# Deferring the last normalisation step by one tile in the final block's drain on the vector engine

A Trainium2 kernel in raw Bass, reviewed for correctness before it was run.

## The reference

~~~python
import numpy as np
import jax
import jax.numpy as jnp
def _softmax(x, axis=-1):
    return jax.nn.softmax(x, axis=axis)
def _gelu(x):
    return jax.nn.gelu(x, approximate=True)
def _silu(x):
    return jax.nn.silu(x)
def _sigmoid(x):
    return jax.nn.sigmoid(x)
def _layernorm(x, axis=-1, eps=1e-05):
    m = jnp.mean(x, axis=axis, keepdims=True)
    v = jnp.var(x, axis=axis, keepdims=True)
    return (x - m) / jnp.sqrt(v + eps)
def _scatter_add(tgt, idx, src, axis=0):
    return tgt.at[idx].add(src)
def _segment_sum(src, seg, n):
    return jax.ops.segment_sum(src, seg, n)
kernel_name = 'mk_adaln_ffn_d1_seqx_r8_5d811b'
def setup_inputs(seed: int=0):
    np.random.seed(seed)
    _w = jnp.asarray
    def _rec_inputs():
        import jax
        import jax.numpy as jnp
        _rk = jax.random.key(seed)
        x = -7.109e-05 + 0.9999 * jax.random.normal(jax.random.fold_in(_rk, 1), (128, 32, 256), jnp.float32)
        _lenS = 32 - jax.random.randint(jax.random.fold_in(_rk, 7), (128,), 0, max(1, 32 // 4) + 1, jnp.int32)
        _lenS2 = 32 - jax.random.randint(jax.random.fold_in(_rk, 8), (128,), 0, max(1, 32 // 4) + 1, jnp.int32)
        itok_B_1_198 = jax.random.randint(jax.random.fold_in(_rk, 11), (128,), 1, 199, jnp.int32)
        return (x, itok_B_1_198)
    x, itok_B_1_198 = _rec_inputs()
    def _L0_cond_setup():
        import jax, jax.numpy as jnp
        import numpy as np
        B, C, T = (128, 32, 256)
        S, D = (200, 32)
        key = jax.random.key(seed)
        k1, k2, k3 = jax.random.split(key, 3)
        x = jax.random.normal(k1, (B, C, T), dtype=jnp.float32)
        conditions = jax.random.randint(k2, (B,), 0, S, dtype=jnp.int64)
        weights = jax.random.normal(k3, (S, C, D), dtype=jnp.float32) / jnp.sqrt(jnp.float32(C))
        return {'x': x, 'conditions': conditions, 'weights': weights}
    _L0_cond_all = _L0_cond_setup()
    _L0_cond_in = {k: v for k, v in _L0_cond_all.items() if k in ('weights',)}
    del _L0_cond_all
    def _L0_ffn_setup():
        import jax, jax.numpy as jnp
        import numpy as np
        HID = 256
        INTER = 1024
        NEXP = 8
        TOPK = 2
        EPS = 1e-05
        def _mock_fused_moe(x, selected_experts, routing_weights, expert_weight):
            y = jnp.einsum('bsh,hd->bsd', x, expert_weight)
            scale = routing_weights.sum(axis=-1, keepdims=True)
            return y * scale
        key = jax.random.key(seed)
        ks = jax.random.split(key, 6)
        s = lambda fan_in: 1.0 / np.sqrt(fan_in)
        return {'hidden_states': jax.random.normal(ks[0], (4, 512, HID), dtype=jnp.float32), 'gate_w': jax.random.uniform(ks[1], (HID, NEXP), jnp.float32, -s(HID), s(HID)), 'up_w': jax.random.uniform(ks[2], (HID, INTER), jnp.float32, -s(HID), s(HID)), 'down_w': jax.random.uniform(ks[3], (INTER, HID), jnp.float32, -s(INTER), s(INTER)), 'expert_weight': jax.random.normal(ks[4], (HID, HID), dtype=jnp.float32), 'ln_gamma': jnp.ones((HID,), jnp.float32), 'ln_beta': jnp.zeros((HID,), jnp.float32)}
    _L0_ffn_all = _L0_ffn_setup()
    _L0_ffn_in = {k: v for k, v in _L0_ffn_all.items() if k in ('gate_w', 'up_w', 'down_w', 'expert_weight', 'ln_gamma', 'ln_beta')}
    del _L0_ffn_all
    return {'x': x, 'itok_B_1_198': itok_B_1_198, 'L0_cond_weights': _L0_cond_in['weights'], 'L0_ffn_gate_w': _L0_ffn_in['gate_w'], 'L0_ffn_up_w': _L0_ffn_in['up_w'], 'L0_ffn_down_w': _L0_ffn_in['down_w'], 'L0_ffn_expert_weight': _L0_ffn_in['expert_weight'], 'L0_ffn_ln_gamma': _L0_ffn_in['ln_gamma'], 'L0_ffn_ln_beta': _L0_ffn_in['ln_beta']}
def reference(x, itok_B_1_198, L0_cond_weights, L0_ffn_gate_w, L0_ffn_up_w, L0_ffn_down_w, L0_ffn_expert_weight, L0_ffn_ln_gamma, L0_ffn_ln_beta):
    import jax
    import jax.numpy as jnp
    def _L0_cond_ref(x, conditions, weights):
        import jax, jax.numpy as jnp
        import numpy as np
        B, C, T = (128, 32, 256)
        S, D = (200, 32)
        w = weights[conditions]
        return jnp.einsum('bct,bcd->bdt', x, w)
    def _L0_ffn_ref(hidden_states, gate_w, up_w, down_w, expert_weight, ln_gamma, ln_beta):
        import jax, jax.numpy as jnp
        import numpy as np
        HID = 256
        INTER = 1024
        NEXP = 8
        TOPK = 2
        EPS = 1e-05
        def _mock_fused_moe(x, selected_experts, routing_weights, expert_weight):
            y = jnp.einsum('bsh,hd->bsd', x, expert_weight)
            scale = routing_weights.sum(axis=-1, keepdims=True)
            return y * scale
        residuals = hidden_states
        logits = jnp.einsum('bsh,he->bse', hidden_states, gate_w)
        routing_weights, selected_experts = jax.lax.top_k(logits, TOPK)
        h = jnp.einsum('bsh,hi->bsi', residuals, up_w)
        h = jnp.square(jax.nn.relu(h))
        shared_out = jnp.einsum('bsi,ih->bsh', h, down_w)
        moe_out = _mock_fused_moe(hidden_states, selected_experts, routing_weights, expert_weight)
        y = shared_out + moe_out
        mu = y.mean(axis=-1, keepdims=True)
        var = jnp.mean(jnp.square(y - mu), axis=-1, keepdims=True)
        return (y - mu) * jax.lax.rsqrt(var + EPS) * ln_gamma + ln_beta
    x = x + _L0_ffn_ref(_L0_cond_ref(x, itok_B_1_198, L0_cond_weights), L0_ffn_gate_w, L0_ffn_up_w, L0_ffn_down_w, L0_ffn_expert_weight, L0_ffn_ln_gamma, L0_ffn_ln_beta)
    return x
_drawn_inputs = setup_inputs
def setup_inputs(seed=0):
    import zlib
    import numpy as np
    out = dict(_drawn_inputs(seed))
    spreads = {'L0_ffn_ln_gamma': (1.0, 0.2), 'L0_ffn_ln_beta': (0.0, 0.1)}
    factors = {}
    for name, (base, spread) in spreads.items():
        noise = np.random.default_rng([zlib.crc32(name.encode()), seed]).standard_normal(out[name].shape)
        drawn = base * np.exp(spread * noise) if base else spread * noise
        out[name] = jnp.asarray(drawn.astype(out[name].dtype))
    for name, factor in factors.items():
        out[name] = (out[name] * factor).astype(out[name].dtype)
    return out
~~~

## The kernel before

This version passed the check below.

~~~python
from contextlib import ExitStack
import concourse.bass as bass
from concourse import mybir
P = 128
ROWS_B, C, T, D = 128, 32, 256, 32
INTER, NEXP = 1024, 8
EPS = 1e-5
Q = P // C
GROUPS = ROWS_B // Q
TILES = 4
BLOCKS = GROUPS // TILES
TOK = TILES * P
K = T // P
CH = INTER // P
EG = T + NEXP
UPB = 4
HALF = CH // 2
UP_PARTS = 2
UP_COLS = INTER // UP_PARTS
DOWN_PARTS = 4
DOWN_CH = CH // DOWN_PARTS
WARM = 26
def adaln_ffn(nc, x, cond, cond_w, gate_w, up_w, down_w, expert_w, gamma, beta, out):
    f32, f32r, i32, bf16 = mybir.dt.float32, mybir.dt.float32r, mybir.dt.int32, mybir.dt.bfloat16
    ALU, ACT = mybir.AluOpType, mybir.ActivationFunctionType
    x_rows = x.rearrange("b c t -> (b c) t").rearrange("(g p) t -> p g t", p=P)
    out_rows = out.rearrange("b c t -> (b c) t").rearrange("(g p) t -> p g t", p=P)
    up_rows = up_w.rearrange("(k p) i -> p k i", p=P)
    table = cond_w.rearrange("s c d -> s (c d)")
    ctx = ExitStack()
    with ctx:
        def sb(name, shape, dt=f32):
            return ctx.enter_context(nc.sbuf_tensor(name, shape, dt))
        def bank(name):
            return ctx.enter_context(nc.psum_tensor(name, [P, 512], f32))
        def sem(name):
            return ctx.enter_context(nc.semaphore(name))
        up_hi = sb("up_hi", [P, K, INTER], f32r)
        up_lo = sb("up_lo", [P, K, INTER], f32r)
        down_hl = sb("down_hl", [P, CH, 2, T], f32r)
        eg_hi = sb("eg_hi", [P, K, EG], f32r)
        eg_lo = sb("eg_lo", [P, K, EG], f32r)
        eg_raw = sb("eg_raw", [P, K, EG])
        gamma_b = sb("gamma_b", [P, T])
        beta_b = sb("beta_b", [P, T])
        x_sb = sb("x_sb", [P, GROUPS, T])
        wd = sb("wd", [P, GROUPS, P])
        cond_col = sb("cond_col", [P, 1], i32)
        warm = sb("warm", [P, 512], bf16)
        hid_hi = sb("hid_hi", [P, 2, K, TOK], f32r)
        hid_lo = sb("hid_lo", [P, 2, K, TOK], f32r)
        relu = sb("relu", [P, 2, TOK])
        square = sb("square", [P, 2, TOK])
        sq_hi = sb("sq_hi", [P, 2, CH, TOK], f32r)
        sq_lo = sb("sq_lo", [P, 2, CH, TOK], f32r)
        top8 = sb("top8", [P, 8])
        scale = sb("scale", [P, 2])
        moe = sb("moe", [P, 2, TILES, T])
        y_half = sb("y_half", [P, T])
        y = sb("y", [P, 2, T])
        stats = sb("stats", [P, 6])
        meanvar = sb("meanvar", [P, 2, 2])
        var_eps = sb("var_eps", [P, 2])
        minus_half = sb("minus_half", [P, 1])
        rstd = sb("rstd", [P, 2])
        result = sb("result", [P, 2, TILES, T])
        result_flat = result[:, :, :, :].rearrange("p a b t -> p (a b t)")
        up_raw = result_flat.rearrange("p (k i) -> p k i", k=K)
        down_raw = result_flat.rearrange("p (c t) -> p c t", c=CH)
        moe_flat = moe[:, :, :, :].rearrange("p a b t -> p (a b t)")
        w_first = moe_flat[0:TILES * Q, 0:C * D]
        w_all = moe_flat[:, C * D:2 * C * D]
        first_dram = nc.dram_tensor("w_first_by_batch", [TILES * Q, C * D], f32, kind="Internal").ap()
        all_dram = nc.dram_tensor("w_by_batch", [ROWS_B, C * D], f32, kind="Internal").ap()
        first_by_q = first_dram.rearrange("(g q) (c d) -> q c g d", q=Q, c=C)
        all_by_q = all_dram.rearrange("(g q) (c d) -> q c g d", q=Q, c=C)
        up_ps = [bank(f"up_ps{n}") for n in range(UPB)]
        hid_ps = bank("hid_ps")
        moe_ps = bank("moe_ps")
        down_ps = [bank(f"down_ps{n}") for n in range(2)]
        x_landed = [sem(f"x_landed{j}") for j in range(BLOCKS)]
        up_landed = [sem(f"up_landed{n}") for n in range(UP_PARTS)]
        cond_landed, down_landed, eg_landed, ln_landed = map(
            sem, ("cond_landed", "down_landed", "eg_landed", "ln_landed"))
        first_gathered, all_gathered, first_written, all_written = map(
            sem, ("first_gathered", "all_gathered", "first_written", "all_written"))
        wd_landed = [sem("wd_landed_block0"), sem("wd_landed_block1"), sem("wd_landed_rest")]
        result_moved = [sem("result_moved_even"), sem("result_moved_odd")]
        warm_ready, consts_ready = map(sem, ("warm_ready", "consts_ready"))
        wd_zeroed = [sem("wd_zeroed_block0"), sem("wd_zeroed_rest")]
        up_hi_ready, up_lo_ready, down_hi_ready, down_lo_ready, eg_hi_ready, eg_lo_ready = map(
            sem, ("up_hi_ready", "up_lo_ready", "down_hi_ready", "down_lo_ready", "eg_hi_ready", "eg_lo_ready"))
        hid_done, up_done, moe_done, down_done = map(sem, ("hid_done", "up_done", "moe_done", "down_done"))
        hid_hi_done, relu_done, sq_hi_done, moe_scaled = map(
            sem, ("hid_hi_done", "relu_done", "sq_hi_done", "moe_scaled"))
        hid_lo_done, square_done, top8_done, scale_done = map(
            sem, ("hid_lo_done", "square_done", "top8_done", "scale_done"))
        y_half_done, y_done, bn_done, stats_done, var_eps_done, centred, result_done = map(
            sem, ("y_half_done", "y_done", "bn_done", "stats_done", "var_eps_done", "centred", "result_done"))
        sq_lo_done, xb_done, rstd_done = map(sem, ("sq_lo_done", "xb_done", "rstd_done"))
        def wait(eng, s, count):
            if count > 0:
                eng.wait_ge(s, count)
        def groups(j):
            return slice(TILES * j, TILES * j + TILES)
        def up_cols(part):
            return slice(UP_COLS * part, UP_COLS * (part + 1))
        def down_chunks(part):
            return slice(DOWN_CH * part, DOWN_CH * (part + 1))
        def round_at(j):
            return (4, 6) if j == 0 else (2, 4)
        def round_bank(j, k):
            return moe_ps if j == 0 and k == 1 else hid_ps
        def last_tile(j, t):
            return j == BLOCKS - 1 and t == TILES - 1
        block = ctx.enter_context(nc.Block())
        @block.sync
        def _(sp):
            sp.dma_start(cond_col[:, :], cond.rearrange("(b o) -> b o", o=1)).then_inc(cond_landed, 16)
            sp.dma_start(x_sb[:, groups(0), :], x_rows[:, groups(0), :]).then_inc(x_landed[0], 16)
            sp.dma_start(up_raw[:, :, up_cols(0)], up_rows[:, :, up_cols(0)]).then_inc(up_landed[0], 16)
            sp.wait_ge(first_gathered, 16)
            sp.dma_start(first_dram, w_first).then_inc(first_written, 16)
            sp.dma_start(up_raw[:, :, up_cols(1)], up_rows[:, :, up_cols(1)]).then_inc(up_landed[1], 16)
            sp.wait_ge(wd_zeroed[0], 1)
            sp.wait_ge(first_written, 16)
            for q in range(Q):
                sp.dma_start(wd[C * q:C * q + C, groups(0), D * q:D * q + D], first_by_q[q]) \
                    .then_inc(wd_landed[0], 16)
            sp.dma_start(eg_raw[:, :, 0:T], expert_w.rearrange("(k p) h -> p k h", p=P)).then_inc(eg_landed, 16)
            sp.dma_start(eg_raw[:, :, T:EG], gate_w.rearrange("(k p) e -> p k e", p=P)).then_inc(eg_landed, 16)
            sp.wait_ge(all_gathered, 16)
            sp.dma_start(all_dram, w_all).then_inc(all_written, 16)
            sp.dma_start(x_sb[:, groups(1), :], x_rows[:, groups(1), :]).then_inc(x_landed[1], 16)
            sp.wait_ge(wd_zeroed[1], 1)
            sp.wait_ge(all_written, 16)
            for q in range(Q):
                sp.dma_start(wd[C * q:C * q + C, groups(1), D * q:D * q + D], all_by_q[q, :, groups(1), :]) \
                    .then_inc(wd_landed[1], 16)
            sp.wait_ge(up_lo_ready, UP_PARTS)
            sp.dma_start(down_raw[:, :, :], down_w.rearrange("(c p) h -> p c h", p=P)).then_inc(down_landed, 16)
            later = slice(2 * TILES, GROUPS)
            for q in range(Q):
                sp.dma_start(wd[C * q:C * q + C, later, D * q:D * q + D], all_by_q[q, :, later, :]) \
                    .then_inc(wd_landed[2], 16)
            sp.dma_start(beta_b[:, :], beta.rearrange("(o t) -> o t", o=1).to_broadcast([P, T])) \
                .then_inc(ln_landed, 16)
            sp.dma_start(gamma_b[:, :], gamma.rearrange("(o t) -> o t", o=1).to_broadcast([P, T])) \
                .then_inc(ln_landed, 16)
            for j in range(2, BLOCKS):
                sp.dma_start(x_sb[:, groups(j), :], x_rows[:, groups(j), :]).then_inc(x_landed[j], 16)
            for j in range(BLOCKS - 1):
                sp.wait_ge(result_done, TILES * j + TILES)
                sp.dma_start(out_rows[:, groups(j), :], result[:, j % 2, :, :]).then_inc(result_moved[j % 2], 16)
            for t in range(TILES):
                n = TILES * (BLOCKS - 1) + t
                sp.wait_ge(result_done, n + 1)
                sp.dma_start(out_rows[:, n:n + 1, :], result[:, 1, t:t + 1, :]).then_inc(result_moved[1], 16)
            sp.wait_ge(result_moved[0], 16 * (BLOCKS // 2))
            sp.wait_ge(result_moved[1], 16 * (BLOCKS // 2 - 1 + TILES))
        @block.tensor
        def _(pe):
            def conditioning(j, k):
                if k == 0:
                    pe.wait_ge(x_landed[j], 16)
                    pe.wait_ge(wd_landed[min(j, 2)], 16 * Q)
                if j > 0:
                    pe.wait_ge(hid_lo_done, K * j + k)
                for t in range(TILES):
                    g = TILES * j + t
                    mm = pe.matmul(round_bank(j, k)[:, P * t:P * t + P], x_sb[:, g, P * k:P * k + P], wd[:, g, :],
                                   start=True, stop=True)
                mm.then_inc(hid_done, 1)
            def up(j, c):
                if j == 0 and c % (CH // UP_PARTS) == 0:
                    pe.wait_ge(up_hi_ready, c // (CH // UP_PARTS) + 1)
                if c == 0:
                    pe.wait_ge(hid_hi_done, K * j + 1)
                wait(pe, square_done, CH * j + c - UPB + 1)
                dst, par = up_ps[c % UPB][:, :], j % 2
                def product(w, k, h, n):
                    return pe.matmul(dst, w[:, k, P * c:P * c + P], h[:, par, k, :], start=(n == 0),
                                     stop=(n == 3 * K - 1))
                product(up_hi, 0, hid_hi, 0)
                if j == 0 and c % (CH // UP_PARTS) == 0:
                    pe.wait_ge(up_lo_ready, c // (CH // UP_PARTS) + 1)
                product(up_lo, 0, hid_hi, 1)
                if c == 0:
                    pe.wait_ge(hid_hi_done, K * j + 2)
                product(up_hi, 1, hid_hi, 2)
                product(up_lo, 1, hid_hi, 3)
                if c == 0:
                    pe.wait_ge(hid_lo_done, K * j + 1)
                product(up_hi, 0, hid_lo, 4)
                if c == 0:
                    pe.wait_ge(hid_lo_done, K * j + 2)
                product(up_hi, 1, hid_lo, 5).then_inc(up_done, 1)
            def down(j, t, half):
                n = TILES * j + t
                if half == 0:
                    wait(pe, y_done, n - 1)
                if j == 0 and t == 0:
                    pe.wait_ge(down_hi_ready, DOWN_PARTS // 2 * (half + 1))
                    pe.wait_ge(down_lo_ready, DOWN_PARTS // 2 * (half + 1))
                if t == 0:
                    pe.wait_ge(sq_hi_done, CH * j + HALF * (half + 1))
                    pe.wait_ge(sq_lo_done, CH * j + HALF * (half + 1))
                dst, par = down_ps[t % 2], j % 2
                for c in range(HALF * half, HALF * half + HALF):
                    a_hi = sq_hi[:, par, c, P * t:P * t + P]
                    a_lo = sq_lo[:, par, c, P * t:P * t + P]
                    if last_tile(j, t):
                        pe.matmul(dst[:, 0:T], a_hi, down_hl[:, c, 0, :], start=(c == 0), stop=False)
                        pe.matmul(dst[:, 0:T], a_hi, down_hl[:, c, 1, :], start=False, stop=False)
                        mm = pe.matmul(dst[:, 0:T], a_lo, down_hl[:, c, 0, :], start=False, stop=(c == CH - 1))
                    else:
                        pe.matmul(dst[:, :], a_hi, down_hl[:, c, :, :].rearrange("p s t -> p (s t)"),
                                  start=(c == 0), stop=False)
                        mm = pe.matmul(dst[:, T:2 * T], a_lo, down_hl[:, c, 0, :], start=False, stop=(c == CH - 1))
                if half == 1:
                    mm.then_inc(down_done, 1)
            def experts(j, t):
                if j == 0 and t == 0:
                    pe.wait_ge(eg_hi_ready, 1)
                    pe.wait_ge(eg_lo_ready, 1)
                wait(pe, moe_scaled, TILES * j + t)
                dst, par = moe_ps[:, 0:EG], j % 2
                for k in range(K):
                    a_hi = hid_hi[:, par, k, P * t:P * t + P]
                    a_lo = hid_lo[:, par, k, P * t:P * t + P]
                    pe.matmul(dst, a_hi, eg_lo[:, k, :], start=(k == 0), stop=False)
                    pe.matmul(dst, a_lo, eg_hi[:, k, :], start=False, stop=False)
                    mm = pe.matmul(dst, a_hi, eg_hi[:, k, :], start=False, stop=(k == K - 1))
                mm.then_inc(moe_done, 1)
            pe.wait_ge(warm_ready, 1)
            for _ in range(WARM):
                pe.matmul(up_ps[0][:, :], warm[:, 0:P], warm[:, :], start=True, stop=True)
            conditioning(0, 0)
            conditioning(0, 1)
            for j in range(BLOCKS + 1):
                for c in range(CH):
                    if j < BLOCKS:
                        up(j, c)
                    if j > 0:
                        down(j - 1, c // 2, c % 2)
                    if j < BLOCKS and c % 2 == 1:
                        experts(j, c // 2)
                    if j + 1 < BLOCKS and c in round_at(j):
                        conditioning(j + 1, round_at(j).index(c))
        @block.scalar
        def _(act):
            def hidden(j, k):
                act.wait_ge(hid_done, K * j + k + 1)
                act.activation(hid_hi[:, j % 2, k, :], round_bank(j, k)[:, :], ACT.Copy).then_inc(hid_hi_done, 1)
            def scale_moe(j, t):
                n = TILES * j + t
                act.wait_ge(scale_done, n + 1)
                act.activation(moe[:, j % 2, t, :], moe_ps[:, 0:T], ACT.Copy, scale=scale[:, t % 2:t % 2 + 1]) \
                    .then_inc(moe_scaled, 1)
            def rectify(j, c):
                n = CH * j + c
                act.wait_ge(up_done, n + 1)
                wait(act, square_done, n - 1)
                act.activation(relu[:, c % 2, :], up_ps[c % UPB][:, :], ACT.Relu).then_inc(relu_done, 1)
                act.wait_ge(relu_done, n + 1)
                act.activation(sq_hi[:, j % 2, c, :], relu[:, c % 2, :], ACT.Square).then_inc(sq_hi_done, 1)
            def split_up(part):
                act.wait_ge(up_landed[part], 16)
                act.activation(up_hi[:, :, up_cols(part)], up_raw[:, :, up_cols(part)], ACT.Copy) \
                    .then_inc(up_hi_ready, 1)
            def split_down(part):
                if part == 0:
                    act.wait_ge(down_landed, 16)
                act.activation(down_hl[:, down_chunks(part), 0, :], down_raw[:, down_chunks(part), :], ACT.Copy) \
                    .then_inc(down_hi_ready, 1)
            split_up(0)
            split_up(1)
            act.wait_ge(eg_landed, 32)
            act.activation(eg_hi[:, :, :], eg_raw[:, :, :], ACT.Copy).then_inc(eg_hi_ready, 1)
            hidden(0, 0)
            hidden(0, 1)
            for j in range(BLOCKS):
                for c in range(CH):
                    if c % 2 == 0 and c > 0:
                        scale_moe(j, c // 2 - 1)
                    if c == 0 and j > 0:
                        scale_moe(j - 1, TILES - 1)
                    if j + 1 < BLOCKS and c - 1 in round_at(j):
                        hidden(j + 1, round_at(j).index(c - 1))
                    rectify(j, c)
                    if j == 0 and c >= CH - DOWN_PARTS:
                        split_down(c - (CH - DOWN_PARTS))
            scale_moe(BLOCKS - 1, TILES - 1)
        @block.vector
        def _(dve):
            def hidden(j, k):
                dve.wait_ge(hid_hi_done, K * j + k + 1)
                dve.tensor_tensor(hid_lo[:, j % 2, k, :], round_bank(j, k)[:, :],
                                  hid_hi[:, j % 2, k, :].bitcast(f32), ALU.subtract).then_inc(hid_lo_done, 1)
            def square_up(j, c):
                n = CH * j + c
                dve.wait_ge(relu_done, n + 1)
                wait(dve, sq_lo_done, n - 1)
                dve.scalar_tensor_tensor(square[:, c % 2, :], up_ps[c % UPB][:, :], 0.0, relu[:, c % 2, :],
                                         ALU.max, ALU.mult).then_inc(square_done, 1)
            def gate(j, t):
                n = TILES * j + t
                dve.wait_ge(moe_done, n + 1)
                dve.max(top8[:, :], moe_ps[:, T:EG]).then_inc(top8_done, 1)
                dve.wait_ge(top8_done, n + 1)
                wait(dve, moe_scaled, n - 1)
                dve.tensor_scalar(scale[:, t % 2:t % 2 + 1], top8[:, 0:1], top8[:, 1:2], None, ALU.add) \
                    .then_inc(scale_done, 1)
            def total(j, t):
                n = TILES * j + t
                dve.wait_ge(down_done, n + 1)
                dve.wait_ge(moe_scaled, n + 1)
                if last_tile(j, t):
                    dve.tensor_tensor(y[:, t % 2, :], down_ps[t % 2][:, 0:T], moe[:, j % 2, t, :], ALU.add) \
                        .then_inc(y_done, 1)
                else:
                    dve.tensor_tensor(y_half[:, :], down_ps[t % 2][:, T:2 * T], moe[:, j % 2, t, :], ALU.add) \
                        .then_inc(y_half_done, 1)
                    dve.wait_ge(y_half_done, n + 1)
                    dve.tensor_tensor(y[:, t % 2, :], down_ps[t % 2][:, 0:T], y_half[:, :], ALU.add) \
                        .then_inc(y_done, 1)
                dve.wait_ge(y_done, n + 1)
                dve.bn_stats(stats[:, :], y[:, t % 2, :]).then_inc(bn_done, 1)
            def moments(j, t):
                n = TILES * j + t
                dve.wait_ge(bn_done, n + 1)
                dve.bn_aggr(meanvar[:, t % 2, :], stats[:, :]).then_inc(stats_done, 1)
                dve.wait_ge(stats_done, n + 1)
                dve.tensor_scalar(var_eps[:, t % 2:t % 2 + 1], meanvar[:, t % 2, 1:2], EPS, None, ALU.add) \
                    .then_inc(var_eps_done, 1)
                dve.scalar_tensor_tensor(y[:, t % 2, :], y[:, t % 2, :], meanvar[:, t % 2, 0:1], gamma_b[:, :],
                                         ALU.subtract, ALU.mult).then_inc(centred, 1)
            def finish(j, t):
                n = TILES * j + t
                dve.wait_ge(centred, n + 1)
                dve.wait_ge(rstd_done, n + 1)
                if t == 0:
                    dve.wait_ge(xb_done, 2 * j + 2)
                    wait(dve, result_moved[j % 2], 16 * (j // 2))
                dve.scalar_tensor_tensor(result[:, j % 2, t, :], y[:, t % 2, :], rstd[:, t % 2:t % 2 + 1],
                                         x_sb[:, TILES * j + t, :], ALU.mult, ALU.add).then_inc(result_done, 1)
            def split_up(part):
                dve.wait_ge(up_hi_ready, part + 1)
                dve.tensor_tensor(up_lo[:, :, up_cols(part)], up_raw[:, :, up_cols(part)],
                                  up_hi[:, :, up_cols(part)].bitcast(f32), ALU.subtract).then_inc(up_lo_ready, 1)
            def split_down(part):
                dve.wait_ge(down_hi_ready, part + 1)
                dve.tensor_tensor(down_hl[:, down_chunks(part), 1, :], down_raw[:, down_chunks(part), :],
                                  down_hl[:, down_chunks(part), 0, :].bitcast(f32), ALU.subtract) \
                    .then_inc(down_lo_ready, 1)
            dve.memset(warm[:, :], 1.0).then_inc(warm_ready, 1)
            dve.memset(wd[:, groups(0), :], 0.0).then_inc(wd_zeroed[0], 1)
            split_up(0)
            split_up(1)
            dve.wait_ge(eg_hi_ready, 1)
            dve.tensor_tensor(eg_lo[:, :, :], eg_raw[:, :, :], eg_hi[:, :, :].bitcast(f32), ALU.subtract) \
                .then_inc(eg_lo_ready, 1)
            hidden(0, 0)
            hidden(0, 1)
            for j in range(BLOCKS + 1):
                for c in range(CH):
                    if j + 1 < BLOCKS and c - 1 in round_at(j):
                        hidden(j + 1, round_at(j).index(c - 1))
                    if j < BLOCKS:
                        square_up(j, c)
                    if j > 0 and c % 2 == 1:
                        if j == 1 and c == 1:
                            dve.wait_ge(ln_landed, 32)
                        total(j - 1, c // 2)
                    if j < BLOCKS and c % 2 == 1:
                        gate(j, c // 2)
                    if j > 0 and c % 2 == 1:
                        moments(j - 1, c // 2)
                        finish(j - 1, c // 2)
                    if j == 0 and c >= CH - DOWN_PARTS:
                        split_down(c - (CH - DOWN_PARTS))
        @block.gpsimd
        def _(pool):
            def split_square(j, c):
                n = CH * j + c
                pool.wait_ge(square_done, n + 1)
                pool.wait_ge(sq_hi_done, n + 1)
                pool.tensor_tensor(sq_lo[:, j % 2, c, :], square[:, c % 2, :], sq_hi[:, j % 2, c, :].bitcast(f32),
                                   ALU.subtract).then_inc(sq_lo_done, 1)
            def add_beta(j, half):
                pool.wait_ge(hid_done, K * j + K)
                if j == 0 and half == 0:
                    pool.wait_ge(ln_landed, 32)
                part = slice(TILES * j + 2 * half, TILES * j + 2 * half + 2)
                pool.tensor_tensor(x_sb[:, part, :], x_sb[:, part, :],
                                   beta_b[:, :].unsqueeze(1).to_broadcast([P, 2, T]), ALU.add).then_inc(xb_done, 1)
            def inverse_std(j, t):
                n = TILES * j + t
                pool.wait_ge(var_eps_done, n + 1)
                pool.tensor_tensor(rstd[:, t % 2:t % 2 + 1], var_eps[:, t % 2:t % 2 + 1], minus_half[:, :], ALU.pow) \
                    .then_inc(rstd_done, 1)
            pool.memset(minus_half[:, :], -0.5).then_inc(consts_ready, 1)
            pool.wait_ge(cond_landed, 16)
            pool.indirect_dma_start(
                out=w_first, out_offset=None, in_=table,
                in_offset=bass.IndirectOffsetOnAxis(ap=cond_col[0:TILES * Q, 0:1], axis=0)) \
                .then_inc(first_gathered, 16)
            pool.indirect_dma_start(
                out=w_all, out_offset=None, in_=table,
                in_offset=bass.IndirectOffsetOnAxis(ap=cond_col[:, 0:1], axis=0)).then_inc(all_gathered, 16)
            pool.memset(wd[:, TILES:GROUPS, :], 0.0).then_inc(wd_zeroed[1], 1)
            pool.wait_ge(consts_ready, 1)
            for j in range(BLOCKS + 1):
                for c in range(CH):
                    if j < BLOCKS:
                        split_square(j, c)
                    if j < BLOCKS and c in (CH - 4, CH - 2):
                        add_beta(j, (c - CH + 4) // 2)
                    if j > 0 and c % 2 == 1:
                        inverse_std(j - 1, c // 2)
_INS = ["x", "itok_B_1_198", "L0_cond_weights", "L0_ffn_gate_w", "L0_ffn_up_w", "L0_ffn_down_w",
        "L0_ffn_expert_weight", "L0_ffn_ln_gamma", "L0_ffn_ln_beta"]
_OUT = ((ROWS_B, C, T), "float32")
def kernel(**inputs):
    import numpy as _np
    import concourse.bacc as _bacc
    from concourse import mybir as _mybir
    from concourse.bass_utils import run_bass_kernel_spmd as _run
    nc = _bacc.Bacc("TRN2", target_bir_lowering=False, num_devices=1)
    arrays, args = {}, []
    for name in _INS:
        a = _np.ascontiguousarray(inputs[name])
        arrays[f"in_{name}_dram"] = a
        args.append(nc.dram_tensor(f"in_{name}_dram", a.shape, _mybir.dt.from_np(a.dtype), kind="ExternalInput").ap())
    shape, dtype = _OUT
    args.append(nc.dram_tensor("out_0_dram", shape, _mybir.dt.from_np(_np.dtype(dtype)), kind="ExternalOutput").ap())
    adaln_ffn(nc, *args)
    r = _run(nc, [arrays], core_ids=[0])
    return r.results[0]["out_0_dram"]
~~~

## The change

In the trip `j == BLOCKS` there is no up-projection left to fill the vector engine, and each tile waits there for GpSimd's inverse standard deviation before it can finish. The change holds `finish` back by one tile in that trip. `total` and `moments` of the next tile then run while GpSimd computes `rstd` for the previous one. The last tile is finished after the loop, and the earlier blocks keep their order.

~~~diff
--- before.py
+++ after.py
@@ -375,11 +375,15 @@
                     if j < BLOCKS and c % 2 == 1:
                         gate(j, c // 2)
                     if j > 0 and c % 2 == 1:
                         moments(j - 1, c // 2)
-                        finish(j - 1, c // 2)
+                        if j < BLOCKS:
+                            finish(j - 1, c // 2)
+                        elif c > 1:
+                            finish(j - 1, c // 2 - 1)
                     if j == 0 and c >= CH - DOWN_PARTS:
                         split_down(c - (CH - DOWN_PARTS))
+            finish(BLOCKS - 1, TILES - 1)
         @block.gpsimd
         def _(pool):
             def split_square(j, c):
                 n = CH * j + c
~~~

## The check

The check is the build for the chip, then a run in the instruction-level simulator with its race detector on. The run must end, and the outputs must be finite and agree with the reference within bounds. The ways it can end:

A. it passes
B. a data race: two accesses to the same memory (SBUF, PSUM or DRAM) that nothing orders, a PSUM bank conflict among them
C. a semaphore race: a wait that different increments can meet, or an increment or clear that is not ordered with a wait and can change what the wait sees
D. deadlock or hang: instructions wait on each other for ever, whether the build finds the cycle, the simulator stops, or the run times out
E. NaN or inf turns up in an output or on the way
F. wrong values: finite, but they differ from the reference by more than the check allows
G. a read of memory that was never written or still holds another tile's data, or an access out of bounds
H. the build refuses the kernel: no space, an operand or instruction that the hardware rules do not allow, or a check of the builder such as low-precision accumulation
I. the chip stops the program with an error

## The review, before the run

Constants: BLOCKS=8, TILES=4, CH=8. Only the DVE stream changes, and only for j=8, which handles block 7 (n=28..31).

**New order on DVE.**
- c=1: total/moments 28.
- c=3: total/moments 29, finish 28.
- c=5: total/moments 30, finish 29.
- c=7: total/moments 31, finish 30.
- After the loops: finish 31.

`c // 2 - 1` gives t=0, 1, 2, and the trailing call gives t=3. The total is 28+3+1=32 `result_done` increments in tile order. SP's waits for 28 and for 29..32 therefore still name the right tiles.

**Deadlock.** GpSimd's `inverse_std(7,t)` needs only `var_eps_done` n+1, which `moments` supplies before any finish of that tile. PE's `down` waits on `y_done`, ACT waits on `scale_done`, and neither waits on a finish. `finish(7,0)` waits for `xb_done` 16 (two per block, eight blocks). It also waits for `result_moved[1]` 48 (blocks 1, 3, 5). Both are reached without this block's stores. No cycle.

**rstd, two columns.** `finish(n)` reads column t%2 after `rstd_done` n+1. GpSimd rewrites that column at n+2, after `var_eps_done` n+3. That increment comes from `moments(n+2)`, which follows `finish(n)` on DVE with waited DVE instructions between them. This holds for 28/30 and 29/31. GpSimd may now write one column while DVE reads the other, but the bytes are disjoint.

**var_eps, two columns.** DVE rewrites column 0 at n=30 after `finish(28)` waited `rstd_done` 29, and column 1 at n=31 after `finish(29)` waited 30. Safe.

**meanvar, stats.** `bn_aggr` at n=30 and 31 follows the finish that waited `centred` for the slot's previous reader. `stats` is protected by the `stats_done` wait in each `moments`. Safe.

**y, two slots; least trusted.** Tile 29's centred value now survives total 30, which uses slot 0, so liveness fits two slots.
- Slot 0: finish 28 reads it at c=3. Total 30 first writes `y_half`, waits `y_half_done` 31, then writes y. That wait covers the earlier finish on the in-order engine.
- Slot 1: finish 29 reads it at the end of c=5. Total 31 takes the `last_tile` branch and writes `y[:, t % 2, :]` directly. Its waits, `down_done` 32 and `moe_scaled` 32, do not depend on finish 29, because PE's `down(7,3)` asks only for `y_done` 30. No semaphore lies between this read and this overwrite. Only DVE program order separates them.

That pair is a write after a read on one strict-FIFO engine. The Trainium skill's VectorE page says the next op does not start until the pipe has drained, and its measured stale case is read-after-write. Here the reader is the older instruction, so it should get the old bytes. The kernel's own semaphores on one engine (`y_half_done`, `y_done`, `centred` and `relu_done` among them) each guard a read-after-write. A detector that demands a semaphore for same-engine write-after-read too would report this place. The earlier version offers no bare DVE case that settles the point.

**Read-after-write in the delayed finish.** `wait_ge(centred, n + 1)` still covers y, and `rstd_done` covers the scalar. Each semaphore has one incrementing engine, so a count that is already one higher does no harm.

**PSUM.** `down_ps` reuse is still guarded by `wait(pe, y_done, n - 1)`, and totals keep their order. `moe` is not rewritten in the drain.

**result and x_sb.** Result slots are distinct per t. SP stores each after its own `result_done`. Both beta halves are covered by the t==0 wait before any block-7 finish.

**Build, bounds, numerics.** There are no new instructions, shapes or dtypes. The arithmetic per tile is identical.

Chances: A 66%, B 26%, C 2%, D 2%, E 0.5%, F 2%, G 0.5%, H 0.5%, I 0.5%.

Forecast: A

## The result

The version failed with a data race.

~~~text
RaceCondition: Single-core race (core 0)
WRITE(y) without proper synchronization with prior op READ(y) which is DVE instruction #369, but this WRITE is only synchronized with DVE instructions through #366.
Prior Instruction I-2828 : DVE TensorScalarPtr wait:S[rstd_done]>=30 out=[dt.float32@result_set+1280:[[2048, 128], [1, 256]]] in=[dt.float32@y_set+256:[[512, 128], [1, 256]], dt.float32@rstd_set+1:[[2, 128], [1, 1]], dt.float32@x_sb_set+7424:[[8192, 128], [1, 256]]] op0=AluOpType.mult reverse0=False op1=AluOpType.add reverse1=False apply_transpose=False is_tensor_scalar_addr=False is_scalar_tensor_tensor=True is_tensor_tensor_scan=False negate_second_output=False  update:S[result_done]++1
Current Instruction I-2831 : DVE TensorTensor wait:S[moe_scaled]>=32 out=[dt.float32@y_set+256:[[512, 128], [1, 256]]] in=[dt.float32@down_ps1_set:[[512, 128], [1, 256]], dt.float32@moe_set+1792:[[2048, 128], [1, 256]]] op=AluOpType.add  update:S[y_done]++1
~~~

## The repair

A later version passed the same check. Against the failing version:

~~~diff
--- before.py
+++ after.py
@@ -315,6 +315,8 @@
                 n = TILES * j + t
                 dve.wait_ge(down_done, n + 1)
                 dve.wait_ge(moe_scaled, n + 1)
+                if j == BLOCKS - 1 and t >= 2:
+                    dve.wait_ge(result_done, n - 1)
                 if last_tile(j, t):
                     dve.tensor_tensor(y[:, t % 2, :], down_ps[t % 2][:, 0:T], moe[:, j % 2, t, :], ALU.add) \
                         .then_inc(y_done, 1)
~~~

## Why

The fault is one reuse of `y` slot 1 in the drain trip j=8. The reader is `finish(7,1)` and the writer is `total(7,3)`.

**Identifying the pair.** The prior instruction waits for `rstd_done` 30, reads `x_sb_set+7424` (29*256) and writes `result_set+1280` (1024+256). It is therefore the finish of tile 29. The current instruction waits for `moe_scaled` 32, reads `moe_set+1792` (1024+768) and writes `y_set+256`. It is the `last_tile` add of tile 31.

**Why nothing orders them.** The changed branch `finish(j - 1, c // 2 - 1)` puts finish 29 at the very end of c=5. At c=7, `total` goes straight to the write of `y[:, t % 2, :]`, because the `last_tile` branch skips `y_half` and its `y_half_done` wait. The two waits in front of it are `down_done` 32 and `moe_scaled` 32, and neither depends on finish 29. Finish 29 increments only `result_done`, which only SP waits for. SP's answer, `result_moved`, is awaited by DVE only at t == 0.

**The numbers in the message.** Counting DVE compute instructions from 1:
- 7 precede the loop: two memsets, two `split_up`, `eg_lo` and two `hidden`.
- The loop adds 14 `hidden`, 64 `square_up`, 64 from `gate` and 4 `split_down`, which makes 153.
- Totals of tiles 0..30 add 93, moments 93 and finishes 0..29 add 30, which makes 369.

So finish 29 is #369. Before it stand the centring of tile 30 (#368), its `var_eps` (#367) and its `bn_aggr` (#366). The newest DVE result that DVE has waited for is `stats_done` 31, which is #366. That matches "through #366" exactly.

**Why the earlier order passed.** Finish 29 then preceded total 30 and moments 30, whose waits on `y_half_done`, `y_done` and `stats_done` covered it before total 31 wrote slot 1. The deferral moved the read behind all of these waits.

**Why slot 0 is clean.** Finish 28 ends c=3. Total 30 writes `y_half` first and waits for `y_half_done` 31 before it writes `y`. That semaphore comes from an instruction after finish 28, so the wait covers it.

**The repair.** `dve.wait_ge(result_done, n - 1)` runs for n=30 and n=31. For n=31 it asks for 30, and the thirtieth `result_done` is finish 29. Only finishes increment that semaphore, in tile order, so the count names the reader. This is a real completion edge placed in front of the write, so it cures the race and does not hide it. It cannot deadlock, because finish 29 precedes total 31 in the DVE stream.

For n=30 it asks for 29, which is finish 28. By the count above, `y_half_done` already covers that pair, so this half is not needed for the reported fault. A guard inside the `last_tile` branch alone should be enough (not run). The call after the loop and the `c // 2 - 1` index are not at fault, and the repair leaves them alone.

The evidence does not say what values the failing version would have produced, since the run stopped at the race. It also does not say whether the deferral saves time.

## On a chip

Probably only the checker objects, though nothing shown settles it. The Trainium skill's TensorE page calls the vector engine's queue strict FIFO, and its VectorE page measures stale data only for a read after a write, while here the older instruction is the reader. The same page says an instruction that is not held starts before the pipe has drained, so no full drain is promised between the two.

## The review in hindsight

The review found the exact pair and wrote "No semaphore lies between this read and this overwrite. Only DVE program order separates them." It then chose A and gave B 26%.

The step that went wrong is resting the forecast on "Here the reader is the older instruction, so it should get the old bytes." That is an argument about the chip, whereas the check runs a race detector. The step assumed that the detector accepts program order on one engine for a write after a read.

Its support was also quoted too broadly. The Trainium skill's VectorE page limits the drain statement: a next op that is not held starts earlier. All operands here start at partition 0, so the page's hold rule on differing start quadrants gives nothing to lean on.

The code offered a better test. In the passing version, every reuse of a `y` slot had a whole tile's DVE waits between the old `finish` and the new write. Slot 0 keeps such a wait through `y_half_done`. Slot 1 at the last tile is the only reuse that loses it, so the change had taken away an order that the passing version always had. The review noted that the earlier version held no bare case, but took this as leaving the point open, when it meant that nothing showed a bare reuse to be accepted.

## What to carry to other kernels

When a consumer is moved later in one engine's stream, list the next write to each buffer it reads and find the awaited semaphore that covers the moved instruction. In this run the detector did not count program order on the Vector engine as order for a write after a read. Waits written for other hazards can protect a buffer's reuse by accident, so check any branch, such as a special last tile, that skips one of them. Here the repair awaited the moved instruction's own completion count before the overwrite, and that version passed the check.
